# A change to a kernel

A Trainium2 kernel in Tile. Each change is traced through the code before it is run; then its result is given, and at the end why.

## The inputs

From the reference program:

~~~python
kernel_name = 'mk_conv_seq_d2_conv_nchw512_64207e'
def setup_inputs(seed: int = 0):
    np.random.seed(seed)
    _w = jnp.asarray
    def _rec_inputs():
        import jax
        import jax.numpy as jnp
        _gk = jax.random.key(seed)
        x = -0.0002928 + 1 * jax.random.normal(jax.random.fold_in(_gk, 1), (8, 512, 32, 32), jnp.float32)
        return x
    x = _rec_inputs()
    def _L0_conv_setup():
        import jax, jax.numpy as jnp
        import numpy as np
        GROUPS = 8
        N_HEADS = 8
        EPS = 1e-05
        key = jax.random.key(seed)
        ks = jax.random.split(key, 3)
        B, C, H, W = (8, 512, 32, 32)
        x = jax.random.normal(ks[0], (B, C, H, W), dtype=jnp.float32)
        qkv_w = jax.random.normal(ks[1], (3 * C, C), dtype=jnp.float32) * (1.0 / np.sqrt(C))
        proj_w = jax.random.normal(ks[2], (C, C), dtype=jnp.float32) * (1.0 / np.sqrt(C))
        return {'x': x, 'norm_gamma': jnp.ones((C,), jnp.float32), 'norm_beta': jnp.zeros((C,), jnp.float32), 'qkv_w': qkv_w, 'qkv_b': jnp.zeros((3 * C,), jnp.float32), 'proj_w': proj_w, 'proj_b': jnp.zeros((C,), jnp.float32)}
    _L0_conv_all = _L0_conv_setup()
    _L0_conv_in = {k: v for k, v in _L0_conv_all.items() if k in ('norm_gamma', 'norm_beta', 'qkv_w', 'qkv_b', 'proj_w', 'proj_b', )}
    del _L0_conv_all
    def _L1_conv_setup():
        import jax, jax.numpy as jnp
        import numpy as np
        EPS = 1e-05
        GROUPS = 8
        NUM_HEADS = 8
        def _group_norm(x, w, b):
            B, C, H, W = x.shape
            xg = x.reshape(B, GROUPS, -1)
            mean = xg.mean(axis=-1, keepdims=True)
            var = xg.var(axis=-1, keepdims=True)
            xn = ((xg - mean) * jax.lax.rsqrt(var + EPS)).reshape(B, C, H, W)
            return xn * w[None, :, None, None] + b[None, :, None, None]
        key = jax.random.key(seed)
        ks = jax.random.split(key, 6)
        C = 512
        s = 1.0 / np.sqrt(C)
        return {'x': jax.random.normal(ks[0], (8, C, 32, 32), dtype=jnp.float32), 'gn_w': jnp.ones((C,), jnp.float32), 'gn_b': jnp.zeros((C,), jnp.float32), 'wq': jax.random.normal(ks[1], (C, C), jnp.float32) * s, 'bq': jnp.zeros((C,), jnp.float32), 'wk': jax.random.normal(ks[2], (C, C), jnp.float32) * s, 'bk': jnp.zeros((C,), jnp.float32), 'wv': jax.random.normal(ks[3], (C, C), jnp.float32) * s, 'bv': jnp.zeros((C,), jnp.float32), 'wp': jax.random.normal(ks[4], (C, C), jnp.float32) * s, 'bp': jnp.zeros((C,), jnp.float32)}
    _L1_conv_all = _L1_conv_setup()
    _L1_conv_in = {k: v for k, v in _L1_conv_all.items() if k in ('gn_w', 'gn_b', 'wq', 'bq', 'wk', 'bk', 'wv', 'bv', 'wp', 'bp', )}
    del _L1_conv_all
    return {
        "x": x,
        "L0_conv_norm_gamma": _L0_conv_in["norm_gamma"],
        "L0_conv_norm_beta": _L0_conv_in["norm_beta"],
        "L0_conv_qkv_w": _L0_conv_in["qkv_w"],
        "L0_conv_qkv_b": _L0_conv_in["qkv_b"],
        "L0_conv_proj_w": _L0_conv_in["proj_w"],
        "L0_conv_proj_b": _L0_conv_in["proj_b"],
        "L1_conv_gn_w": _L1_conv_in["gn_w"],
        "L1_conv_gn_b": _L1_conv_in["gn_b"],
        "L1_conv_wq": _L1_conv_in["wq"],
        "L1_conv_bq": _L1_conv_in["bq"],
        "L1_conv_wk": _L1_conv_in["wk"],
        "L1_conv_bk": _L1_conv_in["bk"],
        "L1_conv_wv": _L1_conv_in["wv"],
        "L1_conv_bv": _L1_conv_in["bv"],
        "L1_conv_wp": _L1_conv_in["wp"],
        "L1_conv_bp": _L1_conv_in["bp"],
    }
~~~

## The kernel

This version passes the check below. Parts that the changes do not touch are left out, as marked.

~~~python
from collections import deque
from contextlib import ExitStack
import concourse.bass as bass
import concourse.tile as tile
from concourse import mybir
from concourse._compat import with_exitstack
from concourse.masks import make_identity
F32 = mybir.dt.float32
I32 = mybir.dt.int32
AF = mybir.ActivationFunctionType
ALU = mybir.AluOpType
AX = mybir.AxisListType
ET = mybir.EngineType
PSUM = bass.MemoryType.PSUM
DRAM = bass.MemoryType.DRAM
P = 128
B, C, H, W = 8, 512, 32, 32
S = H * W
NH = 8
HD = C // NH
GROUPS = 8
EPS = 1e-5
SCALE = HD ** -0.5
NC = C // P
NT = S // P
HALF = S // 2
HP = NH // 2
NVEC = 6 * NC
GAMMA, BETA, BQ, BK, BP, BV = (i * NC for i in range(6))
SUM_LIMIT = 1e10
LEAD = 2
RP = 32
NQ = P // RP
CH = C // 2
A11, S3, A12, A22, S1, S2, S4 = range(7)
NW = 7
K, V, Q, O = range(4)
FACTOR = {1: A11, 2: A12, 3: S4, 4: A22, 5: S1, 6: S2, 7: S3}
ORDER = (1, 5, 6, 2, 7, 3, 4)
OUTER = (1, 2, 6, 5, 7, 3, 4)
QT = HALF // 2
RING = 8
BLOCK = {1: (0, 0), 2: (0, 1), 4: (1, 1)}
class Env:
    def vec(self, layer, which, cc):
        at = layer * NVEC + which + cc
        return self.vec_sb[:, at : at + 1]
def make_constants(nc, const, env, vecs):
    env.vec_sb = const.tile([P, 2 * NVEC], F32, name="vec_sb")
    env.load_vecs = lambda: nc.sync.dma_start(env.vec_sb, vecs)
    gsize = C // GROUPS
    env.blk = const.tile([P, P], F32, name="blk")
    nc.gpsimd.memset(env.blk, 0.0)
    for g in range(P // gsize):
        sl = slice(g * gsize, (g + 1) * gsize)
        nc.gpsimd.memset(env.blk[sl, sl], 1.0 / gsize)
    env.neg_half = const.tile([P, NC], F32, name="neg_half")
    nc.gpsimd.memset(env.neg_half, -0.5)
# ... lines 59 to 62 left out
):
    nc = tc.nc
    xpool = ctx.enter_context(tc.tile_pool(name="xpool", bufs=2))
    acts = ctx.enter_context(tc.tile_pool(name="acts", bufs=1))
    epool = ctx.enter_context(tc.tile_pool(name="epool", bufs=LEAD + 3))
    apool = ctx.enter_context(tc.tile_pool(name="apool", bufs=2))
    small = ctx.enter_context(tc.tile_pool(name="small", bufs=2))
    dram = ctx.enter_context(tc.tile_pool(name="dram", bufs=2, space=DRAM))
    ring = ctx.enter_context(tc.tile_pool(name="ring", bufs=RING))
    wdram = ctx.enter_context(tc.tile_pool(name="wdram", bufs=1, space=DRAM))
    ps, turns = {}, [0]
    out_bias = acts.tile([P, 2, NC], F32, name="out_bias")
    out_step = acts.tile([P, 2, 2], F32, name="out_step")
    bias_step = acts.tile([P, 2, 2, 2], F32, name="bias_step")
    lmax = acts.tile([RP, 2, RP], F32, name="lmax")
    nc.gpsimd.memset(lmax, 1.0)
    rmax = acts.tile([RP, 2, RP], F32, name="rmax")
    nc.gpsimd.memset(rmax, 1.0)
    jobs = [(b0 + i, layer) for b0 in range(0, B, 2) for layer in range(2) for i in range(2)]
    xs = {}
    todo = []
    clock = [0.0]
    def later(delay, fn):
        todo.append((clock[0] + delay, fn))
    def advance(us):
        clock[0] += us
        due = [t for t in todo if t[0] <= clock[0]]
        for t in due:
            todo.remove(t)
            t[1]()
    def banks(half, use):
        if half in ps:
            ps.pop(half)[0].__exit__(None, None, None)
        turns[0] += 1
        guard = tc.tile_pool(
            name=f"ps{half}_{turns[0]}", bufs=2 if use == "two" else 1, space=PSUM,
            side=("left", "right")[half], reuse_waits="tile",
        )
        ps[half] = (guard, guard.__enter__())
    def two_banks(tag, name):
        return ps[0 if tag == "sc" else 1][1].tile([P, 2, HALF], F32, tag=tag, name=name)
    def bank(half, tag, name):
        return ps[half][1].tile([P, HALF], F32, tag=tag, name=name)
    def raw_block(layer, which, i, j):
        if which == O:
            w, at = wp[layer], 0
        else:
            w, at = wqkv[layer], {Q: 0, K: C, V: 2 * C}[which]
        cols = slice(at + i * CH, at + (i + 1) * CH)
        return w[j * CH : (j + 1) * CH, cols].rearrange("(cc p) o -> p cc o", p=P)
    factors, deep = {}, {}
    def load_blocks(w, layer, which):
        for i in range(2):
            for j in range(2):
                nc.sync.dma_start(w[:, 2 * j + i], raw_block(layer, which, i, j))
    def factor(w, part):
        if part == 0:
            nc.vector.tensor_add(w[:, S1], w[:, S3], w[:, A22])
        elif part == 1:
            nc.vector.tensor_sub(w[:, S2], w[:, S1], w[:, A11])
        elif part == 2:
            nc.vector.tensor_sub(w[:, S3], w[:, A11], w[:, S3])
        else:
            nc.vector.tensor_sub(w[:, S4], w[:, A12], w[:, S2])
    def store_factors(w, layer, which):
        keep = wdram.tile([P, NW, 2, CH], F32, name=f"keep_{which}_{layer}")
        nc.sync.dma_start(keep, w)
        factors[which, layer] = keep
    plan, held, raw = deque(), {}, set()
    def fetch():
        if not plan or len(held) == RING:
            return
        key = plan.popleft()
        n, which, o = key
        layer = jobs[n][1]
        w = ring.tile([P, NW, P], F32, tag="w", name=f"w_{which}_{n}_{o}")
        held[key] = w
        if which == V:
            nc.sync.dma_start(wide(w), factors[which, layer][:, FACTOR[o]])
        elif (which, layer, o) in deep:
            nc.sync.dma_start(w, deep[which, layer, o])
        else:
            if o in BLOCK:
                src = raw_block(layer, which, *BLOCK[o])
            else:
                src = factors[which, layer][:, FACTOR[o]]
            nc.sync.dma_start(wide(w), src)
            raw.add(key)
    def prepare(key):
        if key not in raw:
            return
        raw.discard(key)
        n, which, o = key
        w = held[key]
        for part in range(4):
            factor(w, part)
        keep = wdram.tile([P, NW, P], F32, name=f"deep_{which}_{jobs[n][1]}_{o}")
        deep[which, jobs[n][1], o] = keep
        later(1.0, lambda: nc.sync.dma_start(keep, w))
    def used(key):
        del held[key]
        later(2.5, fetch)
    def wide(w):
        return w.rearrange("p a b -> p (a b)")[:, : 2 * CH].rearrange("p (cc o) -> p cc o", cc=2)
    def x_tile(b):
        xs[b] = xpool.tile([P, NC, S], F32, tag="x", name=f"x_{b}")
        return xs[b]
    def load_x(b):
        for cc in range(NC):
            nc.sync.dma_start(xs[b][:, cc, :], x[b, cc * P : (cc + 1) * P, :])
    class Norm:
        def __init__(self, n):
            b, layer = jobs[n]
            self.n, self.b, self.layer = n, b, layer
            self.stats = small.tile([P, NC, 2, 6], F32, tag="stats", name=f"stats_{n}", bufs=1)
            self.mv = small.tile([P, NC, 2], F32, tag="mv", name=f"mv_{n}")
            self.mr = small.tile([P, NC, 2], F32, tag="mr", name=f"mr_{n}")
            self.mul = small.tile([P, NC], F32, tag="mul", name=f"mul_{n}", bufs=1)
        def stat(self, cc, sh):
            nc.vector.bn_stats(
                self.stats[:, cc, sh, :], xs[self.b][:, cc, sh * HALF : (sh + 1) * HALF]
            )
            if sh == 1:
                nc.vector.bn_aggr(
                    self.mv[:, cc, :], self.stats[:, cc, :, :].rearrange("p s k -> p (s k)")
                )
        def gather(self):
            self.dm = dram.tile([NC, P, 2], F32, tag="dm", name=f"dm_{self.n}")
            nc.sync.dma_start(self.dm.rearrange("c p k -> p c k"), self.mv)
            self.gm = small.tile([GROUPS, HD, 2], F32, tag="gm", name=f"gm_{self.n}", bufs=1)
            nc.sync.dma_start(self.gm, self.dm.rearrange("c (h p) k -> (c h) p k", h=2))
        def groups(self):
            n, gm = self.n, self.gm
            gs = small.tile([GROUPS, 6], F32, tag="gs", name=f"gs_{n}", bufs=1)
            ga = small.tile([GROUPS, 2], F32, tag="ga", name=f"ga_{n}", bufs=1)
            gv = small.tile([GROUPS, 1], F32, tag="gv", name=f"gv_{n}", bufs=1)
# ... lines 199 to 204 left out
            dg = dram.tile([GROUPS, 2], F32, tag="dg", name=f"dg_{n}")
# ... lines 206 to 211 left out
        def factors(self, chunks):
            g0 = self.layer * NVEC + GAMMA
            nc.vector.tensor_mul(
                self.mul[:, chunks], self.mr[:, chunks, 1], env.vec_sb[:, g0 : g0 + NC][:, chunks]
            )
        def scale(self, cc, cols=slice(0, S)):
            nc.vector.tensor_scalar(
                xn[0][:, cc, cols], xs[self.b][:, cc, cols], self.mr[:, cc, 0:1],
                self.mul[:, cc : cc + 1], ALU.subtract, ALU.mult,
            )
        def shift(self, cc, cols=slice(0, S)):
            nc.scalar.activation(
                xn[0][:, cc, cols], xn[0][:, cc, cols], AF.Identity,
                bias=env.vec(self.layer, BETA, cc),
            )
        def means_by_products(self, h, again):
            c = slice(2 * h, 2 * h + 2)
            dev = small.tile([P, 2], F32, tag="dev", name=f"dev_{h}", bufs=1)
            def mean():
                pm = bank(0, "v", f"pm_{h}")[:, :2]
                nc.tensor.matmul(pm, env.blk, self.mv[:, c, 0], start=True, stop=True)
                again()
                nc.vector.tensor_copy(self.mr[:, c, 0], pm)
                nc.vector.tensor_sub(dev, self.mv[:, c, 0], self.mr[:, c, 0])
                nc.vector.tensor_mul(dev, dev, dev)
                nc.vector.tensor_add(dev, dev, self.mv[:, c, 1])
            def var():
                pv = bank(1, "v", f"pvar_{h}")[:, :2]
                nc.tensor.matmul(pv, env.blk, dev, start=True, stop=True)
                nc.vector.tensor_scalar(dev, pv, EPS, None, ALU.add)
                nc.gpsimd.tensor_tensor(self.mr[:, c, 1], dev, env.neg_half[:, c], ALU.pow)
            return mean, var
    def norm_steps(n):
        norm = Norm(n)
        def scale(cc):
            if cc == 0:
                norm.factors(slice(0, NC))
                xn[0] = acts.tile([P, NC, S], F32, tag="xn", name=f"xn_{n}")
            norm.scale(cc)
# ... lines 251 to 253 left out
        steps = [norm.groups]
        for cc in range(NC + 1):
            def both(cc=cc):
                if cc > 0:
                    shift(cc - 1)
                if cc < NC:
                    scale(cc)
# ... lines 261 to 264 left out
    def combine(src, t, part):
        b11, b12 = src[:, 0:2, :HALF], src[:, 0:2, HALF:]
        b21, b22 = src[:, 2:4, :HALF], src[:, 2:4, HALF:]
        if part == 0:
            nc.vector.tensor_sub(t[:, 0], b12, b11)
        elif part == 1:
            nc.vector.tensor_sub(t[:, 1], b22, t[:, 0])
        elif part == 2:
            nc.vector.tensor_sub(b12, b22, b12)
        else:
            nc.vector.tensor_sub(t[:, 2], b21, t[:, 1])
    def right(src, t, o):
        if o in (4, 5, 6):
            return t[:, {5: 0, 6: 1, 4: 2}[o]]
        rows = 0 if o in (1, 7) else 2
        cols = slice(0, HALF) if o in (1, 2) else slice(HALF, S)
        return src[:, rows : rows + 2, cols]
    def inner_sums(part, direct):
        if direct:
            d = deep_x[0]
            r = xn[0].rearrange("p (j a) (t b e) -> p j a t b e", a=2, t=2, b=2)
            def blk(a, b):
                return r[:, :, a, :, b, :]
            def at(c):
                return d[:, c].rearrange("p (j t) e -> p j t e", j=2)
        else:
            d = deep_t[0]
            r = tx[0].rearrange("p k a (b e) -> p k a b e", b=2)
            def blk(a, b):
                return r[:, :, a, b, :]
            def at(c):
                return d[:, c]
        if part == 0:
            nc.vector.tensor_sub(at(0), blk(0, 1), blk(0, 0))
        elif part == 1:
            nc.vector.tensor_sub(at(1), blk(1, 1), at(0))
        elif part == 2:
            nc.vector.tensor_sub(at(2), blk(1, 1), blk(0, 1))
        else:
            nc.vector.tensor_sub(at(3), blk(1, 0), at(1))
    def chain(product, put5, put, z, y, u, w):
        def step(o):
            product(o, {1: z, 5: w, 6: z, 2: y, 7: z, 3: u, 4: z}[o], o in (1, 5))
            if o == 1:
                nc.scalar.copy(y, z)
            elif o == 5:
                put5(w)
            elif o == 6:
                nc.scalar.copy(u, z)
            elif o == 2:
                put(0, 0, y)
            elif o == 7:
                put(1, 1, z)
            elif o == 3:
                put(0, 1, u)
            else:
                put(1, 0, z)
        return step
    def half_phase(n, which, group, order):
        steps = []
        for i in range(2):
            z, y, u, w = (bank(i, b, f"{b}_{which}_{n}_{i}") for b in "zyuv")
            steps.append(chain(*group(i), z, y, u, w))
        thunks = []
        for o in order:
            key = (n, which, o)
            turns = (1, 0) if o == order[-1] and n > 0 else (0, 1)
            def first(o=o, i=turns[0]):
                steps[i](o)
                advance(1.72)
            def second(o=o, key=key, i=turns[1]):
                steps[i](o)
                if key in held:
                    used(key)
                advance(1.72)
            thunks += [first, second]
        return thunks
    def v_phase(n, order, first=None):
        vt[0] = acts.tile([P, NT, C], F32, tag="v", name=f"v_{n}")
        dst, src = vt[0], xn[0]
        def group(i):
            s5 = epool.tile([P, 2, HALF], F32, tag="e", name=f"s5_{n}_{i}")[:, 0, :]
            def product(o, ps, start):
                w = first[:, FACTOR[o]] if first is not None else wide(held[n, V, o])
                r = right(src, tx[0], o)
                for ti in range(2):
                    t0 = (2 * i + ti) * P
                    for cc in range(2):
                        nc.tensor.matmul(
                            ps[:, ti * CH : (ti + 1) * CH], r[:, cc, t0 : t0 + P], w[:, cc, :],
                            start=(start and ti == 0 and cc == 0), stop=(cc == 1),
                            skip_group_check=True,
                        )
            def tokens(ps):
                return ps.rearrange("p (t c) -> p t c", t=2)
            def put(oh, sh, ps):
                t0 = sh * NT // 2 + 2 * i
                to_ = dst[:, t0 : t0 + 2, oh * CH : (oh + 1) * CH]
                if sh == 0:
                    nc.scalar.copy(to_, tokens(ps))
                else:
                    nc.vector.tensor_add(to_, tokens(ps), tokens(s5))
            return product, lambda ps: nc.scalar.copy(s5, ps), put
        return half_phase(n, V, group, order)
    def sums_of_four(r, slots):
        def blk(a, b):
            return r[:, a, b * QT : (b + 1) * QT]
        def first():
            nc.vector.tensor_sub(slots[0], blk(0, 1), blk(0, 0))
            nc.vector.tensor_sub(slots[1], blk(1, 1), slots[0])
        def second():
            nc.vector.tensor_sub(slots[2], blk(1, 1), blk(0, 1))
            nc.vector.tensor_sub(slots[3], blk(1, 0), slots[1])
        return first, second
    class OutputSums:
        def __init__(self, n):
            self.n, self.src, self.at = n, qt[0], {}
        def steps(self, c):
            def first():
                n = self.n
                if c == 2:
                    t = to[0][:, 3].rearrange("p a (b e) -> p (a b) e", b=2)
                    slots = [t[:, i, :] for i in range(4)]
                elif c in (3, 4):
                    slots = []
                    for i in range(2):
                        t = apool.tile([P, HALF], F32, tag={3: "px", 4: "rb"}[c], name=f"os_{n}_{c}_{i}")
                        slots += [t[:, :QT], t[:, QT:]]
                else:
                    t = apool.tile([P, 2, HALF], F32, tag="acc", name=f"os_{n}_{c}")
                    t = t.rearrange("p a (b e) -> p (a b) e", b=2)
                    slots = [t[:, i, :] for i in range(4)]
                self.at[c] = slots
                self.pair = sums_of_four(right(self.src, to[0], OUTER[c]), slots)
                self.pair[0]()
            return [first, lambda: self.pair[1]()]
    def deep_phases(n, extra, outs=None):
        dst = {}
        chains = [(which, o) for which in ((O, K, Q) if outs else (K, Q)) for o in OUTER]
        tiles = {}
        def job(which):
            return n - 1 if which == O else n
        def begin(c):
            which, o = chains[c]
            m = job(which)
            b, layer = jobs[m]
            if o == OUTER[0] and which != O:
                name = "k" if which == K else "q"
                dst[which] = acts.tile([P, NC, S], F32, tag=name, name=f"{name}_{n}")
                (kt if which == K else qt)[0] = dst[which]
            if c + 2 < len(chains):
                ahead, oo = chains[c + 2]
                prepare((job(ahead), ahead, oo))
            if which == O and c in (3, 4):
                soon.extend(outs.steps(c + 2))
            e = epool.tile([P, 2, HALF], F32, tag="e", name=f"p_{n}_{c}")
            tiles[which, o] = e
            s5 = small.tile([P, QT], F32, tag="s5", name=f"s5_{n}_{c}", bufs=3)
# ... lines 423 to 426 left out
            if which == O:
                r = right(outs.src, to[0], o)
                sums = outs.at[c]
            else:
                r = right(xn[0], tx[0], o)
                if o in (4, 5, 6):
                    d = deep_t[0][:, :, {5: 0, 6: 1, 4: 2}[o], :]
                else:
                    d = deep_x[0][:, :, {1: 0, 7: 1, 2: 2, 3: 3}[o], :]
                sums = [d[:, i, :] for i in range(4)]
            moving = {
                1: r[:, 0, :QT], 2: r[:, 1, :QT], 3: r[:, 1, QT:],
                5: sums[0], 6: sums[1], 7: sums[2], 4: sums[3],
            }
            lhs = held[m, which, o]
            def bias(oo):
                if o in (1, 6, 7):
                    return None
                oc = oo if o == 2 else 2 + oo
                if which == O:
                    return (
                        out_step[:, layer, oo : oo + 1] if o == 3
                        else out_bias[:, layer, oc : oc + 1]
                    )
                if o == 3:
                    return bias_step[:, layer, int(which == Q), oo : oo + 1]
                return env.vec(layer, BK if which == K else BQ, oc)
            def product(i, ps, start):
                nc.tensor.matmul(
                    ps, lhs[:, FACTOR[i], :], moving[i], start=start, stop=True,
                    skip_group_check=True,
                )
            def put(oo, ph, ps):
                to_ = e[:, oo, ph * QT : (ph + 1) * QT]
                b = bias(oo)
                if ph == 0:
                    if b is None:
                        nc.scalar.copy(to_, ps)
                    else:
                        nc.scalar.activation(to_, ps, AF.Identity, bias=b)
                elif b is None:
                    nc.vector.tensor_add(to_, ps, s5)
                else:
                    nc.vector.scalar_tensor_tensor(to_, ps, b, s5, ALU.add, ALU.add)
            return chain(product, lambda ps: nc.scalar.copy(s5, ps), put, z, y, u, w)
        def end(c):
            which, o = chains[c]
            m = job(which)
            used((m, which, o))
            def p(k):
                return tiles[which, k]
            def add(to_, a, b):
                outer.append(lambda: nc.vector.tensor_add(to_, a, b))
            if which == O:
                b, layer = jobs[m]
                xt = xs[b]
                def more(oh, sh, *parts):
                    to_ = xt[:, 2 * oh : 2 * oh + 2, sh * HALF : (sh + 1) * HALF]
                    for part in parts:
                        add(to_, to_, p(part))
                def done(oh, sh):
                    if layer == 1:
                        rows = slice(oh * CH, (oh + 1) * CH)
                        cols = slice(sh * HALF, (sh + 1) * HALF)
                        last = outer.pop()
                        outer.append(lambda: (last(), nc.sync.dma_start(
                            out[b, rows, cols].rearrange("(c p) s -> p c s", p=P),
                            xt[:, 2 * oh : 2 * oh + 2, cols],
                        )))
# ... lines 496 to 518 left out
            def quarter(oh, sh):
                return d[:, 2 * oh : 2 * oh + 2, sh * HALF : (sh + 1) * HALF]
# ... lines 521 to 533 left out
        live = {}
        soon, outer = deque(), deque()
        def thunk(c, j):
            def go():
                if j == 0:
                    live[c] = begin(c)
                live[c](ORDER[j])
                if ORDER[j] in (7, 3):
                    if soon:
                        soon.popleft()()
                    if outer:
                        outer.popleft()()
                    elif extra and extra[0][0] <= c:
                        extra.popleft()[1]()
                if j == 6:
                    end(c)
                    if c + 1 == len(chains):
                        while outer:
                            outer.popleft()()
                advance(0.43)
            return go
        for which, o in chains[:2]:
            prepare((job(which), which, o))
        at = sorted((7 * c + 2 * j, c, j) for c in range(len(chains)) for j in range(7))
        return [thunk(c, j) for _, c, j in at]
    def plain_weights(n):
        layer = jobs[n][1]
        w = acts.tile([P, NC, C], F32, tag="deep", name="w_last")
        nc.sync.dma_start(w, wp[layer].rearrange("(cc p) o -> p cc o", p=P))
        return w
    def plain_proj(n, w):
        b, layer = jobs[n]
        xt = xs[b]
        for sh in range(2):
            cols = slice(sh * HALF, (sh + 1) * HALF)
            for oc in range(NC):
# ... lines 570 to 578 left out
                )
                nc.sync.dma_start(out[b, oc * P : (oc + 1) * P, cols], xt[:, oc, cols])
                advance(3.5)
    class Attention:
        def __init__(self, n):
            self.n, self.q, self.k, self.v = n, qt[0], kt[0], vt[0]
            if n + 1 == len(jobs):
                self.groups = [(hp, sh) for sh in range(2) for hp in range(HP)]
            else:
                self.groups = [(hp, sh) for hp in range(HP) for sh in range(2)]
            self.steps = [(g, kc) for g in range(len(self.groups)) for kc in range(NT)]
            self.es, self.acc, self.po = {}, {}, {}
        def scores(self, i):
            n, q, k = self.n, self.q, self.k
            groups, steps, es = self.groups, self.steps, self.es
            g, kc = steps[i]
            hp, sh = groups[g]
            sc = two_banks("sc", f"sc_{n}_{i}")
            for h in range(2):
                for j in range(2):
                    r = slice(j * HD, (j + 1) * HD)
                    k0 = kc * P + h * HD
                    nc.tensor.matmul(
                        sc[h * HD : (h + 1) * HD, j, :], k[r, hp, k0 : k0 + HD],
                        q[r, hp, sh * HALF : (sh + 1) * HALF], start=True, stop=True,
                    )
            e = epool.tile([P, 2, HALF], F32, tag="e", name=f"e_{n}_{i}")
# ... lines 606 to 609 left out
        def add(self, i):
            g, kc = self.steps[i]
            acc, e = self.acc, self.es[i]
            if kc == 1:
                acc[g] = apool.tile([P, 2, HALF], F32, tag="acc", name=f"acc_{self.n}_{g}")
                nc.vector.tensor_add(acc[g], self.es[i - 1], e)
            elif kc > 1:
                nc.vector.tensor_add(acc[g], acc[g], e)
        def values(self, i):
            n, v = self.n, self.v
            groups, steps, es, po = self.groups, self.steps, self.es, self.po
            g, kc = steps[i]
            hp, sh = groups[g]
            if kc == 0:
                po[g] = two_banks("po", f"po_{n}_{g}")
            e = es.pop(i)
            for h in range(2):
                r = slice(h * HD, (h + 1) * HD)
                for j in range(2):
                    d0 = (2 * hp + j) * HD
                    nc.tensor.matmul(
                        po[g][j * HD : (j + 1) * HD, h, :], v[r, kc, d0 : d0 + HD], e[r, j, :],
                        start=(kc == 0), stop=(kc == NT - 1),
                    )
        def finish(self, g):
            n, q, m = self.n, self.q, g % 2
            hp, sh = self.groups[g]
            to_ = q[:, hp, sh * HALF : (sh + 1) * HALF]
            if m == 0:
                self.r = small.tile([P, 2, RP], F32, tag="r", name=f"r_{n}_{g}", bufs=1)
                self.place = []
            nc.vector.tensor_reduce(
                self.r[:, m, :], self.acc.pop(g).rearrange("p j (b e) -> p (j b) e", e=RP), AX.X,
                ALU.add, apply_transpose=True,
            )
            p = self.po.pop(g)
            px = apool.tile([P, HALF], F32, tag="px", name=f"px_{n}_{g}")
            nc.scalar.copy(px, p[:, 0, :])
            nc.vector.tensor_add(to_, p[:, 1, :], px)
            self.place.append(to_)
            if m == 0:
                return
            lr = small.tile([RP, NQ, 2, RP], F32, tag="lr", name=f"lr_{n}_{g}", bufs=1)
            for i in range(NQ):
                nc.sync.dma_start(lr[:, i], self.r[i * RP : (i + 1) * RP])
            rd = dram.tile([2, 2, HALF], F32, tag="rd", name=f"rd_{n}_{g}")
            place, rb = self.place, []
            def invert():
                lt = small.tile([RP, 2, RP], F32, tag="lt", name=f"lt_{n}_{g}", bufs=1)
                ri = small.tile([RP, 2, RP], F32, tag="ri", name=f"ri_{n}_{g}", bufs=1)
                rt = small.tile([RP, 2, RP], F32, tag="rt", name=f"rt_{n}_{g}", bufs=1)
                nc.vector.tensor_reduce(lt, lr.rearrange("p a g b -> p g b a"), AX.X, ALU.add)
                nc.vector.reciprocal(ri, lt)
                for i in range(2):
                    nc.vector.transpose(rt[:, i, :], ri[:, i, :])
                nc.sync.dma_start(rd.rearrange("m j (b e) -> (j b) m e", e=RP), rt)
                nc.vector.tensor_max(lmax, lmax, lt)
                nc.vector.tensor_max(rmax, rmax, ri)
                for i in range(2):
                    rb.append(apool.tile([P, HALF], F32, tag="rb", name=f"rb_{n}_{g}_{i}"))
                    for j in range(2):
                        nc.sync.dma_start(
                            rb[i][j * HD : (j + 1) * HD, :],
                            rd[i, j : j + 1, :].to_broadcast([HD, HALF]),
                        )
            def normalise(i):
                nc.vector.tensor_mul(place[i], place[i], rb[i])
            ends = g + 1 == len(self.groups)
            later(6.0 if ends else 7.6, invert)
            later(11.5 if ends else 14.6, lambda: normalise(0))
            later(12.2 if ends else 16.4, lambda: normalise(1))
        def run(self, chores):
            steps = self.steps
            self.add(1)
            for i in range(2, len(steps) + LEAD):
                if i < len(steps):
                    self.scores(i)
                self.values(i - LEAD)
                g, kc = steps[i - LEAD]
                if kc == NT - 1:
                    self.finish(g)
                    advance(0.85)
                if i in chores:
                    chores[i]()
                advance(1.71)
    def judge():
        nc.vector.tensor_max(lmax, lmax, rmax)
        nc.vector.tensor_max(lmax[:, 0, :], lmax[:, 0, :], lmax[:, 1, :])
        worst = small.tile([RP, RP], F32, tag="worst", name="worst", bufs=1)
        nc.vector.tensor_copy(worst, lmax[:, 0, :])
        nc.vector.tensor_reduce(worst[:, 0:1], lmax[:, 0, :], AX.X, ALU.max)
        turned = small.tile([RP, RP], F32, tag="turned", name="turned", bufs=1)
        nc.vector.transpose(turned, worst)
        top = small.tile([1, 1], F32, tag="top", name="top")
        nc.vector.tensor_reduce(top, turned[0:1, :], AX.X, ALU.max)
        nc.vector.tensor_scalar(env.sound, top, SUM_LIMIT, None, ALU.is_le)
    def sums(n):
        def start():
            tx[0] = acts.tile([P, 3, 2, HALF], F32, tag="t", name=f"t_{n}")
            combine(xn[0], tx[0], 0)
        return [start] + [lambda part=part: combine(xn[0], tx[0], part) for part in (1, 2, 3)]
    def out_sums(n, outs):
        def start():
            to[0] = acts.tile([P, 4, 2, HALF], F32, tag="k", name=f"to_{n}")
            combine(outs.src, to[0], 0)
        def part(i):
            return lambda: combine(outs.src, to[0], i)
        steps = outs.steps(0) + [start] + outs.steps(1) + [part(1)] + outs.steps(2)
        steps += outs.steps(3) + [part(2)] + outs.steps(4) + [part(3)]
        for i, step in enumerate(steps):
            later((10.4 if i < 2 else 11.6) + 0.8 * i, step)
    def deep_steps(n):
        def sums_(part, direct):
            if part == 0 and direct:
                d = acts.tile([P, 4, 7, QT], F32, tag="deep", name=f"deep_{n}")
                deep_x[0], deep_t[0] = d[:, :, :4, :], d[:, :, 4:, :]
            inner_sums(part, direct)
        return [
            lambda part=part, direct=direct: sums_(part, direct)
            for direct in (True, False) for part in range(4)
        ]
    def extend_plan(n):
        plan.extend((n, V, o) for o in ORDER)
        plan.extend((n - 1, O, o) for o in ORDER)
        plan.extend((n, which, o) for which in (K, Q) for o in OUTER)
    def make_out_bias(layer, delay):
        rows = [
            epool.tile([P, 2, HALF], F32, tag="e", name=f"rows_{layer}_{i}") for i in range(2)
        ]
        bvb = apool.tile([P, C], F32, tag="px", name=f"bvb_{layer}")
        for i in range(2):
            nc.sync.dma_start(
                rows[i], wrows[layer][i * CH : (i + 1) * CH].rearrange("(oc p) c -> p oc c", p=P)
            )
        nc.sync.dma_start(bvb, bv[layer : layer + 1, :].to_broadcast([P, C]))
        def part(oc):
            r = rows[oc // 2][:, oc % 2, :]
            nc.vector.tensor_mul(r, r, bvb)
            nc.vector.tensor_reduce(out_bias[:, layer, oc : oc + 1], r, AX.X, ALU.add)
            if oc == NC - 1:
                a0 = layer * NVEC + BP
                nc.vector.tensor_add(
                    out_bias[:, layer, :], out_bias[:, layer, :], env.vec_sb[:, a0 : a0 + NC]
                )
                nc.vector.tensor_sub(
                    out_step[:, layer, :], out_bias[:, layer, 0:2], out_bias[:, layer, 2:4]
                )
        for oc in range(NC):
            later(delay + 1.4 * oc, lambda oc=oc: part(oc))
    def first_factors(put, which_layers):
        box = []
        def start():
            box.append(acts.tile([P, 2, NW, 2, CH], F32, tag="deep", name=f"raw_{len(factors)}"))
            for i, (which, layer) in enumerate(which_layers):
                load_blocks(box[0][:, i], layer, which)
        put(3, start)
        at = 14
        for i, (which, layer) in enumerate(which_layers):
            for part in range(4):
                at += 4
                put(at, lambda i=i, part=part: factor(box[0][:, i], part))
            put(at + 1, lambda i=i, which=which, layer=layer: store_factors(
                box[0][:, i], layer, which
            ))
# ... lines 774 to 776 left out
    def idle_products(half, tag, name, cols=HALF):
        nc.tensor.matmul(
            bank(half, tag, name)[:, :cols], env.blk,
            env.blk.unsqueeze(1).to_broadcast([P, HALF // P, P])[:, : cols // P],
            start=True, stop=True,
        )
    for half in range(2):
# ... lines 784 to 786 left out
    def load_chunk(cc):
        for sh in range(2):
            cols = slice(sh * HALF, (sh + 1) * HALF)
            nc.sync.dma_start(xs[0][:, cc, cols], x[0, cc * P : (cc + 1) * P, cols])
    def load_block(w, which, i, j):
        nc.sync.dma_start(w[:, 2 * j + i], raw_block(0, which, i, j))
    v0 = acts.tile([P, NW, 2, CH], F32, tag="q", name="raw_v0")
    k0 = acts.tile([P, NW, 2, CH], F32, tag="k", name="raw_k0")
# ... lines 795 to 808 left out
    xn[0] = acts.tile([P, NC, S], F32, tag="xn", name="xn_0")
# ... lines 810 to 812 left out
    def normed(chunks, cols):
        for cc in chunks:
            norm.scale(cc, cols)
            norm.shift(cc, cols)
    for sh in range(2):
        norm.stat(0, sh)
    for sh in range(2):
        norm.stat(1, sh)
    mean, var = norm.means_by_products(0, lambda: idle_products(0, "y", "again_a"))
    mean()
    var()
    for i in range(3):
        idle_products(i % 2, "y", f"again_b{i}")
    for sh in range(2):
# ... lines 827 to 831 left out
    for sh in range(2):
        norm.stat(3, sh)
    first[0]()
    mean, var = norm.means_by_products(1, lambda: None)
    mean()
    t[0]()
# ... lines 838 to 852 left out
    for part in range(4):
        factor(k0, part)
    store_factors(k0, 0, K)
    for layer in range(2):
        for i, which in enumerate((BK, BQ)):
            a0 = layer * NVEC + which
            nc.gpsimd.tensor_sub(
# ... lines 860 to 862 left out
    def first_plan():
        plan.extend((0, which, o) for which in (K, Q) for o in OUTER)
        for _ in range(RING):
            fetch()
    for i, step in enumerate(deep_steps(0)):
        later(0.2 + 1.7 * i if i < 4 else 5.2 + 1.7 * i, step)
    later(5.0, first_plan)
    later(21.0, lambda: store_factors(v0, 0, V))
    for thunk in first[6:-1]:
        thunk()
    advance(0.0)
    rest = first[-1:]
    extra = deque((0, lambda part=part: factor(q0, part)) for part in range(4))
    extra.append((1, lambda: store_factors(q0, 0, Q)))
    reads, steps = norm_steps(1)
    for n in range(-1, len(jobs)):
        last = n + 1 == len(jobs)
        outs = None
        if n >= 0:
            chores = {}
            def put(i, fn):
                while i in chores:
                    i += 1
                chores[i] = fn
            if last:
                w = plain_weights(n)
            else:
                if n == 0:
                    first_factors(put, [(O, 0), (V, 1)])
                elif n == 1:
                    first_factors(put, [(K, 1), (Q, 1)])
                elif n == 2:
                    first_factors(put, [(O, 1)])
                for i, fn in enumerate(reads if n == 0 else [fn for _, fn in extra]):
                    put(2 + i, fn)
                for i, fn in zip((18, 26, 28, 30, 32, 34, 37, 40, 42, 44), steps + sums(n + 1)):
                    put(i, fn)
                if n > 2:
                    for i, fn in enumerate(deep_steps(n + 1)):
                        put(46 + 2 * i, fn)
                put(61, lambda: (extend_plan(n + 1), [fetch() for _ in range(RING)]))
            assert max(chores, default=0) < NT * len(att.groups)
            att.run(chores)
            banks(0, "one")
            banks(1, "one")
            if last:
                advance(100.0)
                advance(100.0)
                judge()
                plain_proj(n, w)
                break
            outs = OutputSums(n)
            out_sums(n, outs)
            if n in (0, 2):
                later(0.5, lambda layer=jobs[n][1]: make_out_bias(layer, 3.5))
            if n <= 2:
                for i, step in enumerate(deep_steps(n + 1)):
                    later((1.0 if i < 3 else 20.0) + 1.5 * i, step)
            first = v_phase(n + 1, ORDER)
            for thunk in first[:-1]:
                thunk()
            rest = first[-1:]
            extra = deque()
            if jobs[n][1] == 1 and jobs[n][0] + 2 < B:
                extra.append((8, lambda b=jobs[n][0] + 2: (x_tile(b), load_x(b))))
            if n + 2 < len(jobs):
                reads, steps = norm_steps(n + 2)
                extra.extend((14, fn) for fn in reads)
        both = deep_phases(n + 1, extra, outs)
        both[0]()
        rest[0]()
        if n < 0:
            later(12.0, lambda: load_x(1))
        for thunk in both[1:-3]:
            thunk()
# ... lines 938 to 950 left out
):
    nc = tc.nc
    QB = 256
    QPB = QB // P
    const = ctx.enter_context(tc.tile_pool(name="gconst", bufs=1))
    xpool = ctx.enter_context(tc.tile_pool(name="gx", bufs=1))
    acts = ctx.enter_context(tc.tile_pool(name="gacts", bufs=1))
    ppool = ctx.enter_context(tc.tile_pool(name="gp", bufs=4))
    ptpool = ctx.enter_context(tc.tile_pool(name="gpt", bufs=2))
    small = ctx.enter_context(tc.tile_pool(name="gsmall", bufs=2))
    ps_sc = ctx.enter_context(tc.tile_pool(name="gps_sc", bufs=2, space=PSUM))
    ps_tp = ctx.enter_context(tc.tile_pool(name="gps_tp", bufs=2, space=PSUM))
    ps_acc = ctx.enter_context(tc.tile_pool(name="gps_acc", bufs=2, space=PSUM))
    ident = const.tile([P, P], F32, name="ident")
    make_identity(nc, ident)
    wqkv_sb = [const.tile([P, NC, 3 * C], F32, name=f"wqkv_sb{i}") for i in range(2)]
    wp_sb = [const.tile([P, NC, C], F32, name=f"wp_sb{i}") for i in range(2)]
    bv_sb = [const.tile([P, C], F32, name=f"bv_gb{i}") for i in range(2)]
    for i in range(2):
        nc.sync.dma_start(wqkv_sb[i], wqkv[i].rearrange("(cc p) o -> p cc o", p=P))
        nc.sync.dma_start(wp_sb[i], wp[i].rearrange("(cc p) o -> p cc o", p=P))
        nc.sync.dma_start(bv_sb[i], bv[i : i + 1, :].to_broadcast([P, C]))
    def group_norm(layer, xt):
        stats = small.tile([P, NC, 2, 6], F32, tag="stats", name=f"gstats{layer}")
        mv = small.tile([P, NC, 2], F32, tag="mv", name=f"gmv{layer}")
# ... lines 976 to 979 left out
        pm = ps_acc.tile([P, 512], F32, tag="acc", name=f"gpm{layer}")
        nc.tensor.matmul(pm[:, :NC], env.blk, mv[:, :, 0], start=True, stop=True)
        mean = small.tile([P, NC], F32, tag="mean", name=f"gmean{layer}")
        nc.vector.tensor_copy(mean, pm[:, :NC])
        dev = small.tile([P, NC], F32, tag="dev", name=f"gdev{layer}")
# ... lines 985 to 987 left out
        pv = ps_acc.tile([P, 512], F32, tag="acc", name=f"gpvar{layer}")
        nc.tensor.matmul(pv[:, :NC], env.blk, dev, start=True, stop=True)
        var = small.tile([P, NC], F32, tag="var", name=f"gvar{layer}")
        nc.vector.tensor_scalar(var, pv[:, :NC], EPS, None, ALU.add)
        nc.gpsimd.tensor_tensor(var, var, env.neg_half, ALU.pow)
        mul = small.tile([P, NC], F32, tag="mul", name=f"gmul{layer}")
        g0 = layer * NVEC + GAMMA
        nc.vector.tensor_mul(mul, var, env.vec_sb[:, g0 : g0 + NC])
        xn = acts.tile([P, NC, S], F32, tag="xn", name=f"gxn{layer}")
# ... lines 997 to 1005 left out
    def projections(layer, xn):
        w = wqkv_sb[layer]
        q = acts.tile([P, NC, S], F32, tag="q", name=f"gq{layer}")
        k = acts.tile([P, NC, S], F32, tag="k", name=f"gk{layer}")
        v = acts.tile([P, NT, C], F32, tag="v", name=f"gv{layer}")
        for oc in range(NC):
            for which, dst, bias in ((0, q, BQ), (1, k, BK)):
                for sh in range(2):
                    cols = slice(sh * HALF, (sh + 1) * HALF)
                    o0 = which * C + oc * P
                    ps = ps_acc.tile([P, 512], F32, tag="acc", name=f"gpqk{layer}_{oc}_{which}_{sh}")
# ... lines 1017 to 1029 left out
        for t in range(NT):
            ps = ps_acc.tile([P, 512], F32, tag="acc", name=f"gpv{layer}_{t}")
# ... lines 1032 to 1038 left out
    def attention(layer, q, k, v):
        for hp in range(HP):
            for qb in range(S // QB):
                tag = f"{layer}_{hp}_{qb}"
                pT = [
                    ptpool.tile([P, NT, QB], F32, tag="pT", name=f"gpT{tag}_{j}") for j in range(2)
                ]
                for ql in range(QPB):
                    q0 = qb * QB + ql * P
                    for j in range(2):
                        rows = slice(j * HD, (j + 1) * HD)
                        sc = ps_sc.tile([P, S], F32, tag="sc", name=f"gsc{tag}_{ql}_{j}")
# ... lines 1051 to 1056 left out
                        nmax = small.tile([P, 1], F32, tag="nmax", name=f"gnmax{tag}_{ql}_{j}")
                        rsum = small.tile([P, 1], F32, tag="rsum", name=f"grsum{tag}_{ql}_{j}")
                        nc.vector.tensor_reduce(nmax, sc, AX.X, ALU.max, negate=True)
                        e = ppool.tile([P, S], F32, tag="e", name=f"ge{tag}_{ql}_{j}")
# ... lines 1061 to 1063 left out
                        for half in range(2):
                            tp = ps_tp.tile([P, 4, P], F32, tag="tp", name=f"gtp{tag}_{ql}_{j}_{half}")
# ... lines 1066 to 1071 left out
                po = ps_acc.tile([P, 512], F32, tag="acc", name=f"gpo{tag}")
# ... lines 1073 to 1080 left out
    def project_out(layer, o, xt):
        for oc in range(NC):
            for sh in range(2):
                cols = slice(sh * HALF, (sh + 1) * HALF)
                ps = ps_acc.tile([P, 512], F32, tag="acc", name=f"gpp{layer}_{oc}_{sh}")
# ... lines 1086 to 1093 left out
    with tc.For_i(0, B, 1) as b:
        xt = xpool.tile([P, NC, S], F32, tag="x", name="gxt")
        nc.sync.dma_start(xt, x[bass.ds(b, 1)].rearrange("o (cc p) s -> p (o cc) s", p=P))
        for layer in range(2):
# ... lines 1098 to 1113 left out
):
    nc = tc.nc
    env = Env()
    const = ctx.enter_context(tc.tile_pool(name="const", bufs=1))
    env.sound = const.tile([1, 1], I32, name="sound")
# ... lines 1119 to 1124 left out
def kernel(**inputs):
# ... lines 1126 to 1130 left out
    def cols(v):
        return v.reshape(-1, P).T
# ... lines 1133 to 1156 left out
    d = {
        name: nc.dram_tensor(name, v.shape, mybir.dt.from_np(v.dtype), kind="ExternalInput").ap()
        for name, v in arrays.items()
    }
    out = nc.dram_tensor("out_dram", (B, C, S), F32, kind="ExternalOutput").ap()
# ... lines 1162 to 1170 left out
~~~

## The check

Each version is built for the chip and then run in the instruction-level simulator with its race detector on. The run must end, and the outputs must be finite and agree with the reference within bounds. A version can fail by a data race, a semaphore race, a deadlock, NaN or inf, wrong values, a read of memory that it has not written, or a refusal by the build. The simulator fills memory that was never written with NaN and refuses most reads of bytes that still belong to an earlier tile. Tile gives a tile its slot at its first write; tiles of one tag take their slots in the order in which the code first writes them, while other ready work may be reordered; a deadlock over slots is found when the kernel is built. The race detector takes semaphore waits and drains, with what follows from them, as order. Queue order serves between TensorE's matmuls and transposes, except in the row-tile case below; on another engine it does not order a compute instruction's write after an earlier compute instruction's read, whatever the distance. It also counts as data races, when nothing orders them, two engines on one PSUM bank and 32-partition quadrant, reads included; two matmuls from different row tiles of one tiling mode into one bank and quadrant; and two Pool instructions in which different Q7 cores both read or both write the same 16 partitions, the cores being counted from each operand's start partition. A wait on an engine's compute instruction covers its earlier compute instructions. Most reads of SBUF or PSUM bytes last written under another tensor's name are refused, padding included.

## Change 1, to the kernel above

~~~diff
--- before.py
+++ after.py
@@ -385,13 +385,16 @@
                 if c == 2:
                     t = to[0][:, 3].rearrange("p a (b e) -> p (a b) e", b=2)
                     slots = [t[:, i, :] for i in range(4)]
-                elif c in (3, 4):
+                elif c == 3:
                     slots = []
                     for i in range(2):
-                        t = apool.tile([P, HALF], F32, tag={3: "px", 4: "rb"}[c], name=f"os_{n}_{c}_{i}")
+                        t = apool.tile([P, HALF], F32, tag="px", name=f"os_{n}_{c}_{i}")
                         slots += [t[:, :QT], t[:, QT:]]
                 else:
-                    t = apool.tile([P, 2, HALF], F32, tag="acc", name=f"os_{n}_{c}")
+                    if c == 4:
+                        t = apool.tile([P, 2, HALF], F32, tag="rb", name=f"os_{n}_{c}", bufs=1)
+                    else:
+                        t = apool.tile([P, 2, HALF], F32, tag="acc", name=f"os_{n}_{c}")
                     t = t.rearrange("p a (b e) -> p (a b) e", b=2)
                     slots = [t[:, i, :] for i in range(4)]
                 self.at[c] = slots
@@ -637,7 +640,6 @@
             to_ = q[:, hp, sh * HALF : (sh + 1) * HALF]
             if m == 0:
                 self.r = small.tile([P, 2, RP], F32, tag="r", name=f"r_{n}_{g}", bufs=1)
-                self.place = []
             nc.vector.tensor_reduce(
                 self.r[:, m, :], self.acc.pop(g).rearrange("p j (b e) -> p (j b) e", e=RP), AX.X,
                 ALU.add, apply_transpose=True,
@@ -646,14 +648,18 @@
             px = apool.tile([P, HALF], F32, tag="px", name=f"px_{n}_{g}")
             nc.scalar.copy(px, p[:, 0, :])
             nc.vector.tensor_add(to_, p[:, 1, :], px)
-            self.place.append(to_)
             if m == 0:
                 return
+            before = self.groups[g - 1]
+            if before[0] == hp:
+                place = q[:, hp, :].rearrange("p (m e) -> p m e", m=2)
+            else:
+                place = q[:, hp - 1 : hp + 1, sh * HALF : (sh + 1) * HALF]
             lr = small.tile([RP, NQ, 2, RP], F32, tag="lr", name=f"lr_{n}_{g}", bufs=1)
             for i in range(NQ):
                 nc.sync.dma_start(lr[:, i], self.r[i * RP : (i + 1) * RP])
             rd = dram.tile([2, 2, HALF], F32, tag="rd", name=f"rd_{n}_{g}")
-            place, rb = self.place, []
+            rb = []
             def invert():
                 lt = small.tile([RP, 2, RP], F32, tag="lt", name=f"lt_{n}_{g}", bufs=1)
                 ri = small.tile([RP, 2, RP], F32, tag="ri", name=f"ri_{n}_{g}", bufs=1)
@@ -665,19 +671,17 @@
                 nc.sync.dma_start(rd.rearrange("m j (b e) -> (j b) m e", e=RP), rt)
                 nc.vector.tensor_max(lmax, lmax, lt)
                 nc.vector.tensor_max(rmax, rmax, ri)
-                for i in range(2):
-                    rb.append(apool.tile([P, HALF], F32, tag="rb", name=f"rb_{n}_{g}_{i}"))
-                    for j in range(2):
-                        nc.sync.dma_start(
-                            rb[i][j * HD : (j + 1) * HD, :],
-                            rd[i, j : j + 1, :].to_broadcast([HD, HALF]),
-                        )
-            def normalise(i):
-                nc.vector.tensor_mul(place[i], place[i], rb[i])
+                rb.append(apool.tile([P, 2, HALF], F32, tag="rb", name=f"rb_{n}_{g}", bufs=1))
+                for j in range(2):
+                    nc.sync.dma_start(
+                        rb[0][j * HD : (j + 1) * HD],
+                        rd[:, j, :].unsqueeze(0).to_broadcast([HD, 2, HALF]),
+                    )
+            def normalise():
+                nc.vector.tensor_mul(place, place, rb[0])
             ends = g + 1 == len(self.groups)
-            later(6.0 if ends else 7.6, invert)
-            later(11.5 if ends else 14.6, lambda: normalise(0))
-            later(12.2 if ends else 16.4, lambda: normalise(1))
+            later(9.9 if ends else 7.6, invert)
+            later(16.4 if ends else 16.2, normalise)
         def run(self, chores):
             steps = self.steps
             self.add(1)
@@ -714,13 +718,17 @@
             combine(outs.src, to[0], 0)
         def part(i):
             return lambda: combine(outs.src, to[0], i)
-        steps = outs.steps(0) + [start] + outs.steps(1) + [part(1)] + outs.steps(2)
-        steps += outs.steps(3) + [part(2)] + outs.steps(4) + [part(3)]
-        for i, step in enumerate(steps):
-            later((10.4 if i < 2 else 11.6) + 0.8 * i, step)
+        steps = outs.steps(0) + [start] + outs.steps(3) + outs.steps(1) + [part(1)]
+        steps += outs.steps(2) + [part(2)] + outs.steps(4) + [part(3)]
+        early = 9.0 if n in (0, 2) else 3.2
+        times = (0.3, 1.1, 1.9, early, early + 0.8, 15.2, 16.0, 16.8, 18.0, 18.8, 19.6, 20.8, 21.6, 22.4)
+        for at, step in zip(times, steps):
+            later(at, step)
     def deep_steps(n):
+        made = []
         def sums_(part, direct):
-            if part == 0 and direct:
+            if not made:
+                made.append(True)
                 d = acts.tile([P, 4, 7, QT], F32, tag="deep", name=f"deep_{n}")
                 deep_x[0], deep_t[0] = d[:, :, :4, :], d[:, :, 4:, :]
             inner_sums(part, direct)
@@ -895,11 +903,13 @@
                     first_factors(put, [(O, 1)])
                 for i, fn in enumerate(reads if n == 0 else [fn for _, fn in extra]):
                     put(2 + i, fn)
-                for i, fn in zip((18, 26, 28, 30, 32, 34, 37, 40, 42, 44), steps + sums(n + 1)):
+                for i, fn in zip((18, 26, 28, 30, 32, 34, 37, 40, 43, 46), steps + sums(n + 1)):
                     put(i, fn)
+                deep_first = deep_steps(n + 1)
                 if n > 2:
-                    for i, fn in enumerate(deep_steps(n + 1)):
-                        put(46 + 2 * i, fn)
+                    for i, fn in enumerate(deep_first[4:]):
+                        put(50 + 3 * i, fn)
+                    del deep_first[4:]
                 put(61, lambda: (extend_plan(n + 1), [fetch() for _ in range(RING)]))
             assert max(chores, default=0) < NT * len(att.groups)
             att.run(chores)
@@ -914,10 +924,9 @@
             outs = OutputSums(n)
             out_sums(n, outs)
             if n in (0, 2):
-                later(0.5, lambda layer=jobs[n][1]: make_out_bias(layer, 3.5))
-            if n <= 2:
-                for i, step in enumerate(deep_steps(n + 1)):
-                    later((1.0 if i < 3 else 20.0) + 1.5 * i, step)
+                later(0.3, lambda layer=jobs[n][1]: make_out_bias(layer, 3.2))
+            for at, step in zip((4.8, 6.0, 8.9, 10.1, 30.0, 31.5, 33.0, 34.5), deep_first):
+                later(at, step)
             first = v_phase(n + 1, ORDER)
             for thunk in first[:-1]:
                 thunk()
~~~

### Trace

1. The hunks, in order.
 - `OutputSums.steps`: c == 3 keeps two `px` tiles of [P, 512]; c == 4 becomes one [P, 2, 512] tile, tag `rb`, `bufs=1`; c = 0, 1, 5, 6 stay on `acc`.
 - `finish`: `self.place` goes; `place` becomes one [P, 2, 512] view of `q`.
 - `invert`: one `rb` tile and two DMAs replace two tiles and four DMAs.
 - `normalise`: one multiply over the pair; the delays become 9.9/7.6 and 16.4/16.2.
 - `out_sums`: c = 3 moves forward, with a new time list.
 - `deep_steps`: the tile `deep` is made by whichever step runs first.
 - Main loop: chore slots 43, 46 and 50 + 3i; `make_out_bias` at 0.3 with delay 3.2; direct inner sums run after the attention.

2. Space and shape of `rb`. Before: two slots of 512 × 4 = 2048 bytes. Now: one slot of 4096 bytes. Both printed users of the tag pass `bufs=1`, so the pool does not grow. For c == 4, `t.rearrange("p a (b e) -> p (a b) e", b=2)` gives four slices of 256 columns, which is QT. The four slots fit.

3. Does `place` match the two halves of `rb`? In a job that is not the last, the groups are (0,0), (0,1), (1,0), and so on. At g = 1, `before` is (0,0), its hp equals the current one, and `place` is `q[:, 0, :]` split as m = 2 over 1024 columns, so m is sh. At g = 7 it is `q[:, 3, :]`. In the last job the groups are (0,0), (1,0), (2,0), and so on. At g = 1, `before[0]` is 0 and hp is 1, so `place` is `q[:, 0:2, 0:512]` and m is hp − 1, then hp. At g = 7 it is rows 2:4 of the second half. `self.r[:, m, :]` is filled with m = g % 2 and `rd` is indexed by m first, so sums and places agree.

4. The broadcast DMA. `rd[:, j, :]` is [2, 512] with steps 1024 and 1; `unsqueeze(0).to_broadcast([HD, 2, HALF])` makes [64, 2, 512]. The destination `rb[0][j * HD : (j + 1) * HD]` is [64, 2, 512], and j = 0, 1 fill all 128 partitions. A repeated source is allowed: the Trainium skill's DMA page forbids repeated elements only in a destination. Its last dimension is contiguous and its slowest sizes are 64, so descriptors are few. The multiply's three operands all start at partition 0 in SBUF, so the rule about different start quadrants does not bite.

5. Is the single `rb` slot reused too soon? A pair of groups takes 2 × (8 × 1.71 + 0.85) = 29.06. A pair is inverted at 7.6 and normalised at 16.2, before the next pair ends. At the last pair, `run` advances 2.56 after `finish`, so invert falls due 7.34 and normalise 13.84 after the run. The c = 4 tile is first written at 20.8 or later, after normalise in code. Its readers are the O chain's products, ahead of the next attention's first invert. No cycle through `rb` appears.

6. Do the output sums read normalised data? The v thunks advance by 1.72: 1.72, 3.44, ..., 13.76, 15.48. Due steps run in insertion order. The last normalise (13.84) fires at 15.48. Before it run c = 0 (rows 0:2, first half), `start` (rows 0:2), and c = 3, which is o = 5 and reads `t[:, 0]`. All depend only on hp 0 and 1, normalised earlier. c = 1 is o = 2, rows 2:4, due at 15.2, so it fires at 15.48 too; normalise entered `todo` first, during `run`, and runs first. `part(1)` reads b22 at 16.8. This closes on that order.

7. Order of the in-place step. `part(2)` rewrites b12 at 19.6; `start` read b12 at 1.9. c = 4 is o = 7, the second half of rows 0:2, which wants the rewritten block, and comes at 20.8. `part(3)` at 22.4 uses `t[:, 1]`. The step list has 2+1+2+2+1+2+1+2+1 = 14 entries and the times have 14, so `zip` drops nothing. c = 4 has its sums made well before `begin(4)`, about 25 thunks into the deep phase.

8. Does early c = 3 collide with `bvb` on `px`, which has two slots? For n = 0 and 2, `make_out_bias` fires at 1.72, so its parts fall due at 4.92, 6.32, 7.72 and 9.12. The last fires at 10.32. c = 3, due at 9.0 and 9.8, fires in the same advance, and was inserted earlier. So the code writes `os_n_3_1`, needing the second slot, before `part(3)` makes the last read of `bvb`. Can this lock? `first()` writes only the first tile, into the free slot. The second tile waits for `bvb`; its reader `tensor_mul(r, r, bvb)` needs only `rows` and `bvb`, nothing from the new tile. Both are VectorE work, and Tile may take the ready multiply ahead of the blocked subtract; tag order constrains first writes, and `bvb` is already written. The author's margin is missed, but no dependency cycle follows. For other n, c = 3 fires at 3.44 with the attention's `px` tiles already consumed.

9. Who makes `deep` first? For n > 2, chore 50 runs the non-direct part 0; `made` is empty, the tile is made and both `deep_x[0]` and `deep_t[0]` are set. `tx[0]` is complete at chore 46. The direct four follow at 4.8 to 10.1, after `combine` made its last write to `xn[0]` at 43 (part 2), so they read the same blocks as before. For n ≤ 2 the full list runs with eight times, the direct part 0 first. The tag's earlier `raw` tile has its last store at about chore 47; Tile's release covers that DMA.

10. Are all inner sums written before K reads them? The v phase and the start of the deep phase reach about 24.5; K's first chain is about 45 thunks of 0.43 later, near 44. The last inner sum is due at 34.5. `xn` and `tx` are not rewritten until the next attention's chores. The views kept by the previous job's last thunks were taken earlier.

11. Chore collisions. For n = 0, `put` shifts 46 past the factor at 46 and store at 47 to 48; order of the sums stays. For n > 2 the largest slots are 59 and 61, below 64. The last job uses neither `deep_first` nor the later list; `advance(100.0)` runs invert before normalise by insertion.

12. Lines of `begin`, `scores` and `norm_steps` are partly left out; no verdict rests on them. No fault met so far survives its test. The riskiest new access is the second `px` tile of c = 3 against `bvb`, closed by `tensor_mul(r, r, bvb)` not depending on it; a refusal for a slot deadlock is the residual risk. The forecast is a pass.

Verdict before the run: it passes the check (chance of passing: 84 in 100).

### Result

The version deadlocked.

~~~text
DeadlockException: Deadlock detected!
Tile x_2_5495 (needed by I-5496, InstDMACopy from kernel.py::172) is waiting for a slot of tag 'x' of pool 'xpool' (bufs=2); all of that tag's slots are held by x_0_111, x_1_114.
Tile raw_5_2463 (needed by I-2464, InstDMACopy from kernel.py::117) is waiting for a slot of tag 'deep' of pool 'acts' (bufs=1); all of that tag's slots are held by deep_1_1748.
Tile os_0_3_1_1790 (needed by I-1793, InstTensorTensor from kernel.py::376) is waiting for a slot of tag 'px' of pool 'apool' (bufs=2); all of that tag's slots are held by bvb_0_1732, os_0_3_0_1789.
Tile w_0_1_1_1901 (needed by I-1902, InstDMACopy from kernel.py::143) is waiting for a slot of tag 'w' of pool 'ring' (bufs=8); all of that tag's slots are held by w_1_1_4_1655, w_3_0_1_1657, w_3_0_2_1806, w_3_0_3_1841, w_3_0_4_1859, w_3_0_5_1752, w_3_0_6_1782, w_3_0_7_1822.
If the tiles on a line above must be live at the same time, raise bufs= for their tag or give some of them another tag.
  line 1171, in kernel: with tile.TileContext(nc) as tc:
~~~

## Trying a fix

Step 8 found it and wrongly cleared it: os_0_3_1_1790 waits on bvb_0_1732 and os_0_3_0_1789 in 'px'. Unfreed w_1_1_4_1655 suggests stalled VectorE work. A repair must put `part(3)` ahead of both c = 3 steps; moving `early` keeps two slots.

~~~diff
--- before.py
+++ after.py
@@ -721,5 +721,5 @@
         steps = outs.steps(0) + [start] + outs.steps(3) + outs.steps(1) + [part(1)]
         steps += outs.steps(2) + [part(2)] + outs.steps(4) + [part(3)]
-        early = 9.0 if n in (0, 2) else 3.2
+        early = 10.8 if n in (0, 2) else 3.2
         times = (0.3, 1.1, 1.9, early, early + 0.8, 15.2, 16.0, 16.8, 18.0, 18.8, 19.6, 20.8, 21.6, 22.4)
         for at, step in zip(times, steps):
~~~

For n = 0 and 2 the last `bvb` read fires at 10.32, while c = 3, now due at 10.8 and 11.6, fires at 12.04. So `bvb` can be released without the new writes. The sums still come after `start`, before `part(1)`, and long before their O chain. No tile or byte is added. The residual risk is a second fault elsewhere, hidden by the build's refusal. Chance of passing: 86 in 100.

The patched version passed the check.

The pass confirms that both c = 3 steps, emitted after the last bias `part`, let the build finish and the check agree; the patched version was not run on a chip. It does not show how much VectorE work had stalled. The try says that `part(3)` must come before both c = 3 steps, which is more than the fault asks: the first step writes only `os_0_3_0_1789`, which already held a slot, and only the second step needs the slot of `bvb_0_1732`. The patch cures the fault with no added dependency. For n = 0 and 2 it gives up one 1.72 advance of the early c = 3. Other hand-set delays still rest on the insertion order in `advance`.

## Why change 1 failed

The check's text gives the rule: a slot is taken at the first write, and tiles of one tag are first written in code order. The slot comes back only after the old tile's last reader, and here that reader was emitted behind the write on the same engine and did not pass it. In the earlier kernel c = 3 came at 18.0 and 18.8, well after the bias parts.

On a chip. The build stops while the instructions are being ordered, so no program exists and nothing reaches a chip.

The trace in hindsight. Step 8 found the exact pair and order, then dismissed it: "Both are VectorE work, and Tile may take the ready multiply ahead of the blocked subtract". Permission to reorder was assumed, but `fast_path` is traced in `tc.manual_schedule(engines={ET.PE, ET.Activation, ET.DVE})`, where VectorE keeps the written order, so the multiply could not pass. A slot whose release is written after the request on the same engine should have been the leading risk, not a residual one.

Step 12 repeats the error by naming `tensor_mul(r, r, bvb)` as the closing line. The patched version needs no such passing.

Step 8 also says that c = 3 fires at 3.44 for other n. Only its first half does: the second, due at 4.0, fires at 5.16.

To carry over. When a change moves work in a delay queue, list the steps in actual firing order, those that fall into one advance included. Where a full tag's next first write and the last reader of the tile holding the slot are on one engine, check that the write is emitted after that reader. Do not rely on the scheduler's reordering to pass that reader ahead of the write.
